# A change to a kernel

A Trainium2 kernel in raw Bass for eight cores. Each change is traced through the code before it is run; then its result is given, and at the end why.

## The inputs

From the reference program:

~~~python
kernel_name = 'mk_prb_d1_jaxref_1024_1ae2ae'
def setup_inputs(seed: int = 0):
    np.random.seed(seed)
    _w = jnp.asarray
    def _L0_attn_setup():
        import jax, jax.numpy as jnp
        import numpy as np
        D_MODEL = 1024
        NUM_HEADS = 16
        D_K = D_MODEL // NUM_HEADS
        key = jax.random.key(seed)
        ks = jax.random.split(key, 9)
        B, S = (2, 2048)
        s = 1.0 / np.sqrt(D_MODEL)
        x = jax.random.normal(ks[0], (B, S, D_MODEL), dtype=jnp.float32)
        wq = jax.random.normal(ks[1], (D_MODEL, D_MODEL), dtype=jnp.float32) * s
        wk = jax.random.normal(ks[2], (D_MODEL, D_MODEL), dtype=jnp.float32) * s
        wv = jax.random.normal(ks[3], (D_MODEL, D_MODEL), dtype=jnp.float32) * s
        wo = jax.random.normal(ks[4], (D_MODEL, D_MODEL), dtype=jnp.float32) * s
        bq = jax.random.normal(ks[5], (D_MODEL,), dtype=jnp.float32) * 0.01
        bk = jax.random.normal(ks[6], (D_MODEL,), dtype=jnp.float32) * 0.01
        bv = jax.random.normal(ks[7], (D_MODEL,), dtype=jnp.float32) * 0.01
        bo = jax.random.normal(ks[8], (D_MODEL,), dtype=jnp.float32) * 0.01
        return {'x': x, 'wq': wq, 'bq': bq, 'wk': wk, 'bk': bk, 'wv': wv, 'bv': bv, 'wo': wo, 'bo': bo}
    _L0_attn_in = _L0_attn_setup()
    def _L0_ffn_setup():
        import jax, jax.numpy as jnp
        import numpy as np
        CAPACITY_FACTOR = 0.5
        key = jax.random.key(seed)
        ks = jax.random.split(key, 5)
        B, S, D, F = (4, 4096, 1024, 4096)
        scale_in = 1.0 / np.sqrt(D)
        scale_ff = 1.0 / np.sqrt(F)
        return {'hidden_states': jax.random.normal(ks[0], (B, S, D), dtype=jnp.float32), 'w_router': jax.random.normal(ks[1], (D,), dtype=jnp.float32) * scale_in, 'W1': jax.random.normal(ks[2], (D, F), dtype=jnp.float32) * scale_in, 'b1': jnp.zeros((F,), dtype=jnp.float32), 'W2': jax.random.normal(ks[3], (F, D), dtype=jnp.float32) * scale_ff, 'b2': jnp.zeros((D,), dtype=jnp.float32)}
    _L0_ffn_in = _L0_ffn_setup()
    _d = {
        "L0_attn_x": _L0_attn_in["x"],
        "L0_attn_wq": _L0_attn_in["wq"],
        "L0_attn_bq": _L0_attn_in["bq"],
        "L0_attn_wk": _L0_attn_in["wk"],
        "L0_attn_bk": _L0_attn_in["bk"],
        "L0_attn_wv": _L0_attn_in["wv"],
        "L0_attn_bv": _L0_attn_in["bv"],
        "L0_attn_wo": _L0_attn_in["wo"],
        "L0_attn_bo": _L0_attn_in["bo"],
        "L0_ffn_w_router": _L0_ffn_in["w_router"],
        "L0_ffn_W1": _L0_ffn_in["W1"],
        "L0_ffn_b1": _L0_ffn_in["b1"],
        "L0_ffn_W2": _L0_ffn_in["W2"],
        "L0_ffn_b2": _L0_ffn_in["b2"],
    }
    _x0 = _d["L0_attn_x"]
    _d["L0_attn_x"] = jax.random.normal(jax.random.fold_in(jax.random.key(seed), 1), (32, 2048, 1024), dtype=_x0.dtype)
    del _x0
    return _d
~~~

## The kernel

This version passes the check below. Parts that the changes do not touch are left out, as marked.

~~~python
import contextlib
import numpy as np
import ml_dtypes
import concourse.bass as bass
from concourse.bass import IndirectOffsetOnAxis as IOA
import concourse.mybir as mybir
from concourse.bass_utils import run_bass_kernel_spmd
F32 = mybir.dt.float32
BF16 = mybir.dt.bfloat16
U32 = mybir.dt.uint32
AF = mybir.ActivationFunctionType
ALU = mybir.AluOpType
# ... lines 13 to 18 left out
    def up(self, event=None, n=1):
        self.count += n
        if event is not None:
            self.values[self.name, event] = self.count
        return self.handle, n
    def at(self, event):
        if self.counting:
            return self.handle, 1
        return self.handle, self.values[self.name, event]
    def name_now(self, event):
        self.values[self.name, event] = self.count
    def now(self):
        return self.handle, self.count
PAIRS = 8
CHUNKS = 4
STEPS = 8
ROWSTEPS = PAIRS * CHUNKS * STEPS
W1SLOTS = 8
# ... lines 37 to 43 stand in the diff
    units = [("xt", r, t) for t in range(8)]
# ... lines 45 to 49 left out
def out_projection(r, tiles):
    tiles = list(tiles)
    units = [("ot", r, tiles[0])]
    for i, mt in enumerate(tiles):
        if i + 1 < len(tiles):
# ... lines 55 to 68 stand in the diff
        self.R = R
# ... lines 70 to 76 stand in the diff
        for u in self.after:
            self.step[u] = self.N
        self.order = self.before + [u for f in self.fill for u in f] + self.after
# ... lines 80 to 91 stand in the diff
            return self.step[("fl", r, unit[2], 0)] + 1
# ... lines 93 to 106 stand in the diff
        credit = 0.0
        for l in range(ROWSTEPS):
# ... lines 109 to 112 left out
            while True:
# ... lines 114 to 122 left out
                elif able:
                    queue = stream
                else:
# ... lines 126 to 132 stand in the diff
                self.step[unit] = g
# ... lines 134 to 137 left out
        self.turn = {}
        self.turns = []
# ... lines 140 to 147 left out
        self.token_tiles = [u for u in self.order if u[0] in ("ot", "gt", "xt")]
        self.token_index = {u: n for n, u in enumerate(self.token_tiles)}
# ... lines 150 to 156 stand in the diff
        pool = [[] for _ in range(N + 1)]
        vec = [[] for _ in range(N + 1)]
        act = [[] for _ in range(N + 1)]
        def put(plan, s, *task):
            plan[min(max(s, 0), N)].append(task)
        for n, u in enumerate(self.token_tiles):
            if n < 16:
# ... lines 164 to 172 stand in the diff
            for ch in range(2):
                for f in range(32):
                    i = (2 * r + ch) * 32 + f
                    s = step[self.f1_unit(i - W1SLOTS)] if i >= W1SLOTS else 16 + 2 * i
                    if ch == 0 and f < W1SLOTS and r > 0:
                        s = step[("o", r - 1, 15, 1)]
# ... lines 179 to 185 stand in the diff
            if n >= WQSLOTS:
# ... lines 187 to 198 stand in the diff
                    put(sp, a - 4, "x", r + 1, t)
# ... lines 200 to 241 stand in the diff
    def f2_unit(self, i):
        return ("f2", i // 16, i // 8 % 2, i % 8, 3)
    def wq_units(self, n):
        return (("q", "k", "v")[n % 3], n // 24, n // 3 % 8, 3)
def build_program(S, D, F, R):
    values = {}
    plan = Plan(R)
    _write_program(S, D, F, R, plan, values, True)
    return _write_program(S, D, F, R, plan, values, False)
def _write_program(S, D, F, R, plan, values, counting):
    ST = S // 128
    DT = D // 128
    FT = F // 128
    SEL = S // 2
    NMS = SEL // 128
    N = plan.N
    nc = bass.Bass("TRN2", target_bir_lowering=False)
    est = contextlib.ExitStack()
    def din(name, shape, dt=F32):
        return nc.dram_tensor(name, shape, dt, kind="ExternalInput").ap()
    def scratch(name, shape, dt):
        return nc.dram_tensor(name, shape, dt, kind="Internal").ap()
    x_hbm = din("x", [R, S, D])
    out_hbm = nc.dram_tensor("out", [R, S, D], F32, kind="ExternalOutput").ap()
    wqkv_h = din("wqkv", [24, 128, D])
# ... lines 267 to 279 left out
    wqkvd = scratch("wqkvd", [24, 128, D], BF16)
# ... lines 281 to 283 left out
    xnd = [scratch(f"xnd{k}", [S, D], BF16) for k in range(2)]
    od = scratch("od", [2, S, D], BF16)
    scd = scratch("scd", [1, S], F32)
    combd = scratch("combd", [S, 2], F32)
    out_rows = out_hbm.rearrange("r s d -> (r s) d")
    def signal(name):
        return Signal(est.enter_context(nc.semaphore(name)), name, values, counting)
    def signals(name, n):
        return [signal(f"{name}{k}") for k in range(n)]
    CONST, LATE = signal("CONST"), signal("LATE")
# ... lines 294 to 308 stand in the diff
    bq_sb, bk_sb, b1_sb = sb("bq_sb", [128, DT]), sb("bk_sb", [128, DT]), sb("b1_sb", [128, FT])
    hb1 = sb("hb1", [128, FT])
    b2_sb, wr_sb = sb("b2_sb", [128, D]), sb("wr_sb", [128, D])
    id_sb = sb("id_sb", [128, 128], BF16)
    lt_sb = sb("lt_sb", [128, 128])
# ... lines 314 to 318 left out
    nm, nmr, r1p = sb("nm", [128, ST]), sb("nmr", [128, ST]), sb("r1p", [128, ST])
    r_sb, dots = sb("r_sb", [128, ST]), sb("dots", [128, ST])
    sc = sb("sc", [128, 2, ST])
    gth = sb("gth", [128, ST])
    rka, rkb, rkc = sb("rka", [128, ST]), sb("rkb", [128, ST]), sb("rkc", [128, ST])
    rk_u = sb("rk_u", [128, ST], U32)
    comb_sb = sb("comb_sb", [128, ST, 2])
# ... lines 326 to 328 left out
    wq_sb = sb("wq_sb", [128, WQSLOTS, DT, 128], BF16)
    xn_T = sb("xn_T", [128, DT, S], BF16)
    q_sb, k_sb = sb("q_sb", [128, 2, S], BF16), sb("k_sb", [128, 2, S], BF16)
# ... lines 332 to 344 stand in the diff
        bo_sb = es.enter_context(nc.sbuf_tensor("bo_sb", [128, D], F32))
        oT = es.enter_context(nc.sbuf_tensor("oT", [128, 2, DT, 128], BF16))
        ost = es.enter_context(nc.sbuf_tensor("ost", [128, 2, D], F32))
        sB = es.enter_context(nc.sbuf_tensor("sB", [128, S], F32))
        junk = es.enter_context(nc.sbuf_tensor("junk", [128, S], BF16))
    h_sb = sb("h_sb", [128, FT, 512], BF16)
    y_sb = sb("y_sb", [128, 4, D])
    w2_sb = sb("w2_sb", [128, 2, FT, 128], BF16)
    ps_s = [est.enter_context(nc.psum_tensor(f"ps_s{k}", [128, 1024], F32)) for k in range(2)]
    ps_v = est.enter_context(nc.psum_tensor("ps_v", [128, 2, 512], F32))
    with contextlib.ExitStack() as es:
        ps_t = [es.enter_context(nc.psum_tensor(f"ps_t{k}", [128, DT, 128], BF16)) for k in range(2)]
    ps_f = [est.enter_context(nc.psum_tensor(f"ps_f{k}", [128, 512], F32)) for k in range(2)]
    def step_of(g):
        return g // ROWSTEPS, g // 32 % PAIRS, g // STEPS % CHUNKS, g % STEPS
    def x_tile(r, t):
        return x0[:, t, :] if r == 0 else xst[:, t % 2, :]
# ... lines 362 to 375 stand in the diff
            return ACT.at(("out of bank", turn))
# ... lines 377 to 384 stand in the diff
            if i >= 2:
                eng.wait_ge(*VEC.at(("out of bank", plan.turn[plan.wq_units(3 * i - 4)])))
            eng.dma_start(out=bv_sb[:, i % 2, :], in_=bv_h[i % PAIRS]).then_inc(*BVL[i % 2].up(i, 16))
        def task(t):
            kind = t[0]
            if kind == "tok":
                n = t[1]
# ... lines 392 to 398 stand in the diff
                    src = xnd[u[1] % 2]
                eng.dma_start(out=tok[:, n % TOKSLOTS, :], in_=src[u[2] * 128:(u[2] + 1) * 128, :]).then_inc(*TOK[n % TOKSLOTS].up(n, 16))
            elif kind == "w1":
                i = t[1]
# ... lines 403 to 409 stand in the diff
            elif kind == "w2":
                i = t[1]
# ... lines 412 to 418 stand in the diff
                load_wq(t[1])
# ... lines 420 to 437 left out
            elif kind == "xnst":
                r, k = t[1], t[2]
                eng.wait_ge(*VEC.at(("xn", r, k)))
                if k == 0 and r > 1:
                    eng.wait_ge(*FILL.at(("gt", r - 2, NMS - 1)))
                eng.dma_start(out=xnd[r % 2][k * 128:(k + 1) * 128, :], in_=xnb[:, k % 2, :]).then_inc(*XNST[k % 2].up((r, k), 16))
                XNST[k % 2].name_now(("row", r))
            elif kind == "basest":
# ... lines 446 to 452 stand in the diff
            elif kind == "ostage":
                b = t[1]
                r, p, c, _ = step_of(b * STEPS)
                eng.wait_ge(*VEC.at(("norm", b)))
                if r > 1 and p == 0 and c < 2:
                    eng.wait_ge(*FILL.at(("ot", r - 2, ST - 1)))
# ... lines 459 to 473 stand in the diff
            elif kind == "combld":
                r = t[1]
                eng.wait_ge(*COMBW.at(r))
# ... lines 477 to 480 left out
        eng.dma_start(out=id_sb[:, :], in_=id_h).then_inc(*CONST.up("all", 16))
        for t in range(ST):
            eng.dma_start(out=x0[:, t, :], in_=x_hbm[0, t * 128:(t + 1) * 128, :]).then_inc(*X0[t].up((0, t), 16))
            if t == 4:
# ... lines 485 to 500 stand in the diff
        for sem in BASEST:
# ... lines 502 to 510 stand in the diff
            k = done[0]
            done[0] += 1
            if k >= 2:
                eng.wait_ge(*CONV[k % 2].now())
            eng.dma_start(out=out, in_=in_).then_inc(*CONV[k % 2].up(name, 16))
        def power(r, t):
            eng.wait_ge(*VEC.at(("var", r, t)))
            eng.tensor_tensor(r0[:, t:t + 1], ve[:, t:t + 1], half[:, 0:1], ALU.pow).then_inc(*POOL.up(("pow", r, t)))
        def task(t):
# ... lines 520 to 522 left out
            elif kind == "base":
# ... lines 524 to 527 left out
                eng.tensor_scalar(x_tile(r, k), x_tile(r, k), r1p[:, k:k + 1], nmr[:, k:k + 1], ALU.mult, ALU.add).then_inc(*POOL.up(("base", r, k)))
            elif kind == "gather":
                n = t[1]
# ... lines 531 to 538 stand in the diff
            elif kind == "scatter":
                r, m = t[1], t[2]
                eng.wait_ge(*VEC.at(("gated", r, m)))
                if m == 0:
                    for sem in (() if r == 0 else BASEST):
                        eng.wait_ge(*sem.at(("row", r)))
                eng.indirect_dma_start(
                    out=out_rows, out_offset=IOA(idxu[:, r % 2, m:m + 1], 0), in_=y_sb[:, m % 4, :], in_offset=None,
                    compute_op=ALU.add, element_offset=r * S * D).then_inc(*SCAT[m % 4].up((r, m // 4), 16))
# ... lines 548 to 564 stand in the diff
            elif kind == "cvwq":
                convert(("wq", t[1]), wqkvd[t[1]], wqkv_h[t[1]])
            elif kind == "cvw2":
# ... lines 568 to 584 stand in the diff
        def unit(u):
# ... lines 586 to 591 left out
            if kind in ("q", "k"):
                _, r, p, n = u
# ... lines 594 to 600 stand in the diff
                _, r, p, n = u
# ... lines 602 to 608 stand in the diff
                        mm = eng.matmul(bank[:, i * 128:(i + 1) * 128], xn_T[:, k, kt * 128:(kt + 1) * 128], wq_sb[:, w % WQSLOTS, k, :], start=(k == 0), stop=(k == DT - 1))
            elif kind in ("xt", "ot", "gt"):
# ... lines 611 to 639 stand in the diff
        def score(g):
# ... lines 641 to 671 left out
        for g in range(N):
            if g + 1 < N:
                score(g + 1)
            for u in plan.fill[g]:
                unit(u)
# ... lines 677 to 682 stand in the diff
                eng.activation(attn[:, g % 2, i].rearrange("p a q -> p (a q)"), ps_s[i][:, :], AF.Exp, scale=0.125)._wait_ge(*SCORE.at((g, i))).then_inc(*ACT.up(("exp", g, i)))
# ... lines 684 to 698 left out
        def unit(u):
            if u[0] == "f1":
                gelu(u[1], u[2], u[3])
            elif u[0] == "fl":
                gelu(u[1], u[2], 32 + 2 * u[3])
# ... lines 704 to 714 stand in the diff
        exps(0)
        for g in range(N):
            if g + 1 < N:
                exps(g + 1)
            for u in plan.fill[g]:
# ... lines 720 to 725 stand in the diff
        ACT.name_now(("xnT", 0, t))
    def vector_program(eng):
        def v(inst, event=None):
            if VEC.count:
                inst._wait_ge(*VEC.now())
            inst.then_inc(*VEC.up(event))
# ... lines 732 to 749 left out
            v(eng.tensor_scalar(r1p[:, c], r_sb[:, c], 1.0, None, ALU.add), ("r1p", r, t))
        def dot(r, t):
            c = slice(t, t + 1)
            v(eng.scalar_tensor_tensor(xnb[:, t % 2, :], x_tile(r, t), nm[:, c], wr_sb[:, :], ALU.add, ALU.mult, accum_out=dots[:, c]), ("dot", r, t))
# ... lines 754 to 782 stand in the diff
        def gated(r, m):
            v(eng.tensor_single_scalar(y_sb[:, m % 4, :], y_sb[:, m % 4, :], comb2[:, r % 2, m, 1:2], ALU.mult), ("gated", r, m))
        def hidden(r, ch, f):
            i = f % RING
# ... lines 787 to 793 stand in the diff
            v(eng.scalar_tensor_tensor(h_sb[:, f, :], gs[:, i, :], 1.0, gy[:, i, :], ALU.add, ALU.mult), ("h", r, ch, f))
# ... lines 795 to 798 left out
        def gelu(r, ch, slot, u=None):
            if slot >= 4:
                hidden(r, ch, slot - 4)
# ... lines 802 to 811 stand in the diff
                gelu(u[1], u[2], u[3], u)
# ... lines 813 to 841 left out
            elif kind == "ot":
# ... lines 843 to 854 stand in the diff
                _, r, ch, s, _ = u
                if s == 0 and r + ch > 0:
                    for sem in SCAT:
# ... lines 858 to 866 left out
            v(eng.tensor_tensor(ostg[:, b % 2].rearrange("p q (h c) -> p h q c", h=2), pv[:, :, :, 0:64], rec[:, :, :].unsqueeze(3).to_broadcast([128, 2, 4, 64]), ALU.mult), ("norm", b))
        def task(t):
# ... lines 869 to 873 left out
            elif kind == "dot0":
# ... lines 875 to 887 stand in the diff
            while units and units[0][0] != "xt":
# ... lines 889 to 909 left out
                task(t)
# ... lines 911 to 916 stand in the diff
# ... lines 917 to 922 left out
def _host_layouts(inputs, n_cores):
# ... lines 924 to 926 left out
    D, F = W1.shape
    DT, FT = D // 128, F // 128
    S = x.shape[1]
# ... lines 930 to 949 left out
    B = x.shape[0]
    R = B // n_cores
    return [dict(com, x=np.ascontiguousarray(x[c * R:(c + 1) * R]))
            for c in range(n_cores)]
def kernel(**inputs):
    x = inputs["L0_attn_x"]
    B, S, D = x.shape
    F = inputs["L0_ffn_W1"].shape[1]
# ... lines 958 to 962 left out
~~~

## The check

Each version is built for the chip and then run in the instruction-level simulator with its race detector on. The run must end, and the outputs must be finite and agree with the reference within bounds. A version can fail by a data race, a semaphore race, a deadlock, NaN or inf, wrong values, a read of memory that it has not written, or a refusal by the build. The simulator fills memory that was never written with NaN and refuses most reads of bytes that still belong to an earlier tile. The race detector takes semaphore waits and drains, with what follows from them, as order. Queue order serves between TensorE's matmuls and transposes, except in the row-tile case below; on another engine it does not order a compute instruction's write after an earlier compute instruction's read, whatever the distance. It also counts as data races, when nothing orders them, two engines on one PSUM bank and 32-partition quadrant, reads included; two matmuls from different row tiles of one tiling mode into one bank and quadrant; and two Pool instructions in which different Q7 cores both read or both write the same 16 partitions, the cores being counted from each operand's start partition. A wait on an engine's compute instruction covers its earlier compute instructions. Most reads of SBUF or PSUM bytes last written under another tensor's name are refused, padding included.

## Change 1, to the kernel above

~~~diff
--- before.py
+++ after.py
@@ -37,7 +37,7 @@
 TOKSLOTS = 3
 WQSLOTS = 4
 RING = 4
-COST = {"q": 8, "k": 8, "v": 8, "o": 8, "f1": 8, "f2": 8, "ot": 2, "gt": 2, "xt": 2, "fl": 0}
+COST = {"q": 8, "k": 8, "v": 8, "o": 8, "f1": 8, "f2": 8, "ot": 2, "gt": 2, "xt": 2, "fl": 0, "p7": 1, "o7": 1}
 def row_projections(r, p):
     return [(w, r, p, n) for w in ("q", "k", "v") for n in range(4)]
 def first_projections(r):
@@ -55,14 +55,20 @@
             units.append(("ot", r, tiles[i + 1]))
         units += [("o", r, mt, 0), ("o", r, mt, 1)]
     return units
-def feed_forward(r):
-    units = [("gt", r, m) for m in range(4)]
+def feed_forward(r, ahead):
+    head = ahead[-4:]
+    units = ahead[:-4]
+    for m in range(4):
+        units += head[m:m + 1] + [("gt", r, m)]
     for ch in range(2):
         units += [("f1", r, ch, f) for f in range(32)]
         units += [("fl", r, ch, 0), ("fl", r, ch, 1)]
         if ch == 0:
-            units += [("gt", r, m) for m in range(4, 8)]
-        units += [("f2", r, ch, s, i) for s in range(8) for i in range(4)]
+            units += [("gt", r, m) for m in range(4, 7)]
+        for s in range(8):
+            units += [("f2", r, ch, s, i) for i in range(4)]
+            if ch == 0 and s == 0:
+                units.append(("gt", r, 7))
     return units
 class Plan:
     def __init__(self, R):
@@ -70,7 +76,7 @@
         self.N = R * ROWSTEPS
         self.fill = [[] for _ in range(self.N + 1)]
         self.before = [u for u in first_projections(0)]
-        self.after = out_projection(R - 1, range(12, 16))
+        self.after = [("p7", R - 1, 3)]
         self.step = {u: -1 for u in self.before}
         for r in range(R):
             self.place_row(r)
@@ -80,12 +86,13 @@
         self.banks()
         self.loads()
     def first_ffn(self, r):
-        return r * ROWSTEPS + (37 if r == 0 else 46)
+        return r * ROWSTEPS + (36 if r == 0 else 44)
     def ready(self, unit):
         kind, r = unit[0], unit[1]
         if kind in ("ot", "o"):
-            c = unit[2] // 4
-            return r * ROWSTEPS + 224 + 8 * (c + 1) + 3
+            return self.rows_stored(r, unit[2]) + 3
+        if kind == "p7":
+            return r * ROWSTEPS + 224 + 8 * (unit[2] + 1) + 1
         if kind == "gt":
             return self.first_ffn(r) if unit[2] < 4 else 0
         if kind == "fl" and unit[3] == 1:
@@ -93,14 +100,19 @@
         if kind == "f2":
             return self.step[("f1", r, unit[2], 31)] + 2
         return 0
+    def rows_stored(self, r, mt):
+        if r == self.R - 1 and mt >= 8:
+            return r * ROWSTEPS + 192 + 8 * (mt // 4 + 1)
+        return r * ROWSTEPS + 224 + 8 * (mt // 4 + 1)
     def place_row(self, r):
         stream = []
         if r > 0:
             stream += out_projection(r - 1, range(16))
-        stream += feed_forward(r)
+        stream = feed_forward(r, stream)
         if r == self.R - 1:
-            for c in range(3):
-                stream += out_projection(r, range(4 * c, 4 * c + 4))
+            stream += out_projection(r, [12, 13, 14, 15, 8, 9, 10, 11])
+            stream += out_projection(r, range(8))
+            stream += [("p7", r, 2)] + [("o7", r, mt, n) for mt in range(8, 12) for n in range(2)]
         quota = [row_projections(r, p + 1) for p in range(PAIRS - 1)]
         quota.append(first_projections(r + 1) if r + 1 < self.R else [])
         left = sum(COST[u[0]] for part in [stream, *quota] for u in part)
@@ -126,7 +138,7 @@
                     credit = min(credit, 4.0)
                     break
                 cost = COST[queue[0][0]]
-                if cost > 0 and credit < cost / 2 and not (queue is part and l % 32 >= 28):
+                if cost > 0 and credit < cost / 2 and not (queue is part and l % 32 >= 28) and l < ROWSTEPS - 1:
                     break
                 unit = queue.pop(0)
                 self.fill[g].append(unit)
@@ -150,7 +162,7 @@
     def ln_step(self, r, t):
         return (r - 1) * ROWSTEPS + 16 + 12 * t
     def rank_step(self, r, t):
-        return r * ROWSTEPS + (13 + t if r == 0 else 4 + 2 * t)
+        return r * ROWSTEPS + (12 + t if r == 0 else 4 + 2 * t)
     def loads(self):
         N, R, step = self.N, self.R, self.step
         sp = [[] for _ in range(N + 1)]
@@ -164,9 +176,9 @@
                 continue
             s = step[self.token_tiles[n - TOKSLOTS]]
             if u[0] == "ot":
-                put(sp, max(s, u[1] * ROWSTEPS + 224 + 8 * (u[2] // 4 + 1) + 1), "tok", n)
+                put(sp, max(s, self.rows_stored(u[1], u[2]) + 1), "tok", n)
             elif u[0] == "xt":
-                put(sp, max(s, self.ln_step(u[1], u[2]) + 4), "tok", n)
+                put(sp, max(s, self.ln_step(u[1], u[2]) + 5), "tok", n)
             else:
                 put(pool, max(s, self.rank_step(u[1], 15) + 6), "gather", n)
         for r in range(R):
@@ -179,7 +191,7 @@
                     put(sp, s, "w1", i)
                 for s8 in range(8):
                     i = (2 * r + ch) * 8 + s8
-                    s = step[self.f2_unit(i - 2)] if i >= 2 else 70 + i
+                    s = step[self.f2_unit(i - 2)] if i >= 2 else 78 + i
                     put(sp, s, "w2", i)
             put(sp, step[("f1", r, 1, 31)], "wo", r)
         for n in range(R * PAIRS * 3):
@@ -187,12 +199,14 @@
                 put(sp, step[self.wq_units(n - WQSLOTS)], "wq", n)
             if n % 3 == 2 and n >= 6:
                 put(sp, step[self.wq_units(n - 6)], "bv", n // 3)
-        for g in range(0, N, STEPS):
+        for g in range(0, N - 2 * STEPS, STEPS):
             put(sp, g + STEPS, "ostage", g // STEPS)
         for r in range(R):
             put(sp, step[("f2", r, 1, 7, 3)], "bo", r)
             for mt in range(16):
                 put(pool, step[("o", r, mt, 1)] + 1, "oadd", r, mt)
+                if r == R - 1 and 8 <= mt < 12:
+                    put(pool, step[("o7", r, mt, 1)] + 1, "oadd7", r, mt)
             if r + 1 < R:
                 for t in range(16):
                     a = self.ln_step(r + 1, t)
@@ -200,42 +214,47 @@
                     put(vec, a, "stats", r + 1, t)
                     put(pool, a, "pow", r + 1, t)
                     put(vec, a + 1, "norm", r + 1, t)
-                    put(pool, a + 2, "base", r + 1, t)
-                    put(sp, a + 2, "xnst", r + 1, t)
-                    put(sp, a + 3, "basest", r + 1, t)
-                put(act, self.ln_step(r + 1, 15) + 2, "gate", r + 1)
+                    put(vec, a + 2, "xn", r + 1, t)
+                    put(pool, a + 3, "base", r + 1, t)
+                    put(sp, a + 3, "xnst", r + 1, t)
+                    put(sp, a + 4, "basest", r + 1, t)
+                a = self.ln_step(r + 1, 15)
+                put(act, a + 3, "gate", r + 1)
+                put(vec, a + 3, "turn", r + 1)
+                put(sp, a + 4, "scst", r + 1)
             k0 = self.rank_step(r, 0)
-            put(sp, k0 - 3, "scst", r)
-            put(sp, k0 - 2, "scld", r)
+            put(sp, k0 - (2 if r == 0 else 4), "scld", r)
             for t in range(16):
                 put(vec, self.rank_step(r, t), "rank", r, t)
+                put(pool, self.rank_step(r, t), "comb", r, t)
             k1 = self.rank_step(r, 15)
-            put(vec, k1 + 1, "place", r)
-            put(pool, k1 + 1, "comb", r)
-            put(sp, k1 + 4, "combld", r)
+            put(sp, k1 + 2, "combld", r)
             put(vec, k1 + 5, "index", r)
             for ch in range(2):
                 g = step[("f2", r, ch, 7, 3)]
                 for i in range(4):
-                    put(vec, g + 1, "gated", r, 4 * ch + i)
-                    put(pool, g + 2, "scatter", r, 4 * ch + i)
+                    put(vec, g + 1 + i, "gated", r, 4 * ch + i)
+                    put(pool, g + 2 + i, "scatter", r, 4 * ch + i)
         for t in range(16):
             put(vec, t // 2, "dot0", t)
             put(pool, t // 2 + 1, "base", 0, t)
             put(sp, t // 2 + 2, "basest", 0, t)
         put(act, 9, "gate", 0)
+        put(vec, 8, "turn", 0)
+        put(sp, 9, "scst", 0)
         for k in range(16):
             put(pool, 1 + 3 * k, "cvw1", k)
         for n in range(6, 24):
             put(pool, step[self.wq_units(n - WQSLOTS)] - 10, "cvwq", n)
+        for n in range(4):
+            put(pool, 140 + 4 * n, "cvwq", n)
         for s8 in range(8):
             put(pool, 50 + 6 * s8, "cvw2", s8)
         put(pool, 150, "cvwo", 0)
-        rank = {"pow": 0, "gather": 1, "scatter": 2, "oadd": 2, "comb": 3, "cvw1": 4, "cvwq": 4, "cvw2": 4, "cvwo": 4, "base": 5,
+        rank = {"pow": 0, "gather": 1, "scatter": 2, "oadd": 2, "oadd7": 3, "comb": 3, "cvw1": 4, "cvwq": 4, "cvw2": 4, "cvwo": 4, "base": 5,
                 "tok": 0, "w1": 1, "w2": 1, "wq": 1, "bv": 1, "wo": 1, "bo": 1, "x": 2, "ostage": 3, "scst": 2, "scld": 2, "combld": 2, "xnst": 4, "basest": 4}
         for tasks in sp + pool:
             tasks.sort(key=lambda t: rank[t[0]])
-        sp[N].sort(key=lambda t: t[0] == "tok")
         self.sp, self.pool, self.vec, self.act = sp, pool, vec, act
     def f1_unit(self, i):
         return ("f1", i // 64, i // 32 % 2, i % 32)
@@ -294,15 +313,15 @@
     CONV = signals("CONV", 2)
     X0 = signals("X0", 16)
     XLD, BASEST, XNST = signals("XLD", 2), signals("BASEST", 2), signals("XNST", 2)
-    BASE0, XN0 = signal("BASE0"), signals("XN0", TOKSLOTS)
+    BASE0, XN0 = signals("BASE0", 2), signal("XN0")
     TOK, GATH = signals("TOK", TOKSLOTS), signals("GATH", TOKSLOTS)
-    WQL, BVL = signals("WQL", WQSLOTS), signals("BVL", 2)
+    WQ0, WQL, BVL = signals("WQ0", WQSLOTS), signals("WQL", WQSLOTS), signals("BVL", 2)
     W1L, W2L = signals("W1L", W1SLOTS), signals("W2L", 2)
     WOL, BOL = signal("WOL"), signal("BOL")
     OSTG = signals("OSTG", 2)
-    OADD, SCAT = signals("OADD", 2), signals("SCAT", 4)
+    OADD, OADD7, SCAT = signals("OADD", 2), signal("OADD7"), signals("SCAT", 4)
     SCST, SCLD, COMBW, COMBR = signal("SCST"), signal("SCLD"), signal("COMBW"), signal("COMBR")
-    FILL, SCORE, VALUE = signal("FILL"), signal("SCORE"), signal("VALUE")
+    FILL, SCORE, VALUE, END = signal("FILL"), signal("SCORE"), signal("VALUE"), signal("END")
     ACT, VEC, POOL = signal("ACT"), signal("VEC"), signal("POOL")
     def sb(name, shape, dt=F32):
         return est.enter_context(nc.sbuf_tensor(name, shape, dt))
@@ -332,13 +351,17 @@
     v_sb = sb("v_sb", [128, 2, ST, 2, 66], BF16)
     attn = sb("attn", [128, 2, 2, 2, 512], BF16)
     ostg = sb("ostg", [128, 2, 4, 128], BF16)
+    with nc.sbuf_tensor("xn0", [128, ST, D], BF16) as xn0:
+        pass
     w1_sb = sb("w1_sb", [128, W1SLOTS, DT, 128], BF16)
     wo_sb = w1_sb[:, :, :, :].rearrange("p k a b -> p k (a b)")
+    gy, gs = sb("gy", [128, RING, 512]), sb("gs", [128, RING, 512])
     xst = sb("xst", [128, 2, D])
+    with nc.sbuf_tensor("s16", [2 * ST, 128], F32) as s16:
+        pass
     xnb = sb("xnb", [128, 2, D], BF16)
     tok = sb("tok", [128, TOKSLOTS, D], BF16)
     xng_T = sb("xng_T", [128, DT, 512], BF16)
-    gy, gs = sb("gy", [128, RING, 512]), sb("gs", [128, RING, 512])
     with nc.sbuf_tensor("x0", [128, ST, D], F32) as x0:
         pass
     with contextlib.ExitStack() as es:
@@ -362,14 +385,24 @@
     def landed_x(r, t):
         return X0[t].at((r, t)) if r == 0 else XLD[t % 2].at((r, t))
     def stored_base(r, t):
-        return BASE0.at("all") if r == 0 else BASEST[t % 2].at((r, t))
+        return BASE0[t // 8].at("all") if r == 0 else BASEST[t % 2].at((r, t))
     def wq_index(r, p, w):
         return (r * PAIRS + p) * 3 + w
-    conversions = [("wq", n) for n in range(6)]
+    conversions = [("wq", n) for n in range(4, 6)]
     for tasks in plan.pool:
         conversions += [(t[0][2:], t[1]) for t in tasks if t[0] in ("cvw1", "cvwq", "cvw2", "cvwo")]
     def converted(kind, n):
         return CONV[conversions.index((kind, n)) % 2].at((kind, n))
+    def end_bank(q):
+        if q < 2:
+            return [ps_s[q][:, 0:512], ps_s[q][:, 512:1024]]
+        if q == 2:
+            return [ps_v[:, 0, :], ps_v[:, 1, :]]
+        return [ps_f[(len(plan.turns) + n) % 2][:, :] for n in range(2)]
+    def end_tile(q):
+        return (gy, gs)[q % 2][:, q // 2 * 2:q // 2 * 2 + 2, :].rearrange("p a c -> p (a c)")
+    def weights_there(w):
+        return WQ0[w].at(w) if w < WQSLOTS else WQL[w % WQSLOTS].at(w)
     def emptied(turn):
         u = plan.turns[turn]
         if u[0] == "xt" and u[1] == 0:
@@ -377,8 +410,7 @@
         return VEC.at(("out of bank", turn))
     def sync_program(eng):
         def load_wq(n):
-            if n >= WQSLOTS:
-                eng.wait_ge(*FILL.at(plan.wq_units(n - WQSLOTS)))
+            eng.wait_ge(*FILL.at(plan.wq_units(n - WQSLOTS)))
             eng.wait_ge(*converted("wq", n % 24))
             eng.dma_start(out=wq_sb[:, n % WQSLOTS].rearrange("p k m -> p (k m)"), in_=wqkvd[n % 24]).then_inc(*WQL[n % WQSLOTS].up(n, 16))
         def load_bv(i):
@@ -392,7 +424,7 @@
                 u = plan.token_tiles[n]
                 eng.wait_ge(*FILL.at(plan.token_tiles[n - TOKSLOTS]))
                 if u[0] == "ot":
-                    eng.wait_ge(*OSTG[u[2] // 4 % 2].at((u[1] * PAIRS + 7) * CHUNKS + u[2] // 4))
+                    eng.wait_ge(*OSTG[u[2] // 4 % 2].at(plan.rows_stored(u[1], u[2]) // STEPS - 1))
                     src = od[u[1] % 2]
                 else:
                     eng.wait_ge(*XNST[u[2] % 2].at((u[1], u[2])))
@@ -403,7 +435,9 @@
                 f = i % 32
                 if i >= W1SLOTS:
                     eng.wait_ge(*FILL.at(plan.f1_unit(i - W1SLOTS)))
-                if i % 64 < W1SLOTS and i >= 64:
+                if i < W1SLOTS:
+                    eng.wait_ge(*XN0.at("all"))
+                elif i % 64 < W1SLOTS:
                     eng.wait_ge(*FILL.at(("o", i // 64 - 1, 15, 1)))
                 eng.wait_ge(*converted("w1", f // 2))
                 eng.dma_start(out=w1_sb[:, i % W1SLOTS].rearrange("p k m -> p (k m)"), in_=w1d[f]).then_inc(*W1L[i % W1SLOTS].up(i, 16))
@@ -412,7 +446,7 @@
                 if i >= 2:
                     eng.wait_ge(*FILL.at(plan.f2_unit(i - 2)))
                 else:
-                    eng.wait_ge(*BASE0.at("all"))
+                    eng.wait_ge(*BASE0[1].at("all"))
                 eng.wait_ge(*converted("w2", i % 8))
                 eng.dma_start(out=w2_sb[:, i % 2].rearrange("p f c -> p (f c)"), in_=w2d[i % 8]).then_inc(*W2L[i % 2].up(i, 16))
             elif kind == "wq":
@@ -446,7 +480,7 @@
                 r, k = t[1], t[2]
                 eng.wait_ge(*POOL.at(("base", r, k)))
                 if r == 0:
-                    eng.dma_start(out=out_hbm[r, k * 128:(k + 1) * 128, :], in_=x0[:, k, :]).then_inc(*BASE0.up("all", 16))
+                    eng.dma_start(out=out_hbm[r, k * 128:(k + 1) * 128, :], in_=x0[:, k, :]).then_inc(*BASE0[k // 8].up("all", 16))
                 else:
                     eng.dma_start(out=out_hbm[r, k * 128:(k + 1) * 128, :], in_=xst[:, k % 2, :]).then_inc(*BASEST[k % 2].up((r, k), 16))
                     BASEST[k % 2].name_now(("row", r))
@@ -459,15 +493,15 @@
                 eng.dma_start(out=od[r % 2, c * 512:(c + 1) * 512, p * 128:(p + 1) * 128].rearrange("(q p) d -> p q d", p=128), in_=ostg[:, b % 2]).then_inc(*OSTG[b % 2].up(b, 16))
             elif kind == "scst":
                 r = t[1]
-                eng.wait_ge(*VEC.at(("score", r)))
+                eng.wait_ge(*VEC.at(("turned", r)))
                 if r > 0:
                     eng.wait_ge(*SCLD.at(r - 1))
-                eng.dma_start(out=scd[0].rearrange("(t p) -> p t", p=128), in_=sc[:, r % 2, :], allow_slow_non_contiguous=True).then_inc(*SCST.up(r, 16))
+                eng.dma_start(out=scd[0].rearrange("(t p) -> t p", p=128), in_=s16[r % 2 * ST:(r % 2 + 1) * ST, :]).then_inc(*SCST.up(r, 16))
             elif kind == "scld":
                 r = t[1]
                 eng.wait_ge(*SCST.at(r))
                 if r == 0:
-                    eng.wait_ge(*BASE0.at("all"))
+                    eng.wait_ge(*BASE0[0].at("all"))
                 else:
                     eng.wait_ge(*FILL.at(("f2", r - 1, 1, 7, 3)))
                 eng.dma_start(out=sB[:, :], in_=scd[0].partition_broadcast(128)).then_inc(*SCLD.up(r, 16))
@@ -485,16 +519,13 @@
                 for dst, src in ((bq_sb, bq_h), (bk_sb, bk_h), (b1_sb, b1_h)):
                     eng.dma_start(out=dst[:, :], in_=src).then_inc(*CONST.up("all", 16))
                 load_bv(0)
-        for n in range(WQSLOTS):
-            load_wq(n)
         for dst, src in ((wr_sb, wr_h), (b2_sb, b2_h), (lt_sb, lt_h)):
             eng.dma_start(out=dst[:, :], in_=src).then_inc(*LATE.up("all", 16))
         eng.dma_start(out=comb_sb[:, :, 0:1], in_=tok_h.unsqueeze(2), allow_slow_non_contiguous=True).then_inc(*LATE.up("all", 16))
         load_bv(1)
         for t in range(ST):
             eng.wait_ge(*ACT.at(("xn0", t)))
-            eng.dma_start(out=xnd[0][t * 128:(t + 1) * 128, :], in_=tok[:, t % TOKSLOTS, :]).then_inc(*XN0[t % TOKSLOTS].up(t, 16))
-            XN0[t % TOKSLOTS].name_now(("row", 0))
+            eng.dma_start(out=xnd[0][t * 128:(t + 1) * 128, :], in_=xn0[:, t, :]).then_inc(*XN0.up("all", 16))
         for g in range(N + 1):
             for t in plan.sp[g]:
                 task(t)
@@ -502,9 +533,11 @@
             eng.wait_ge(*sem.at(("row", R - 1)))
         for sem in SCAT:
             eng.wait_ge(*sem.at((R - 1, 1)))
-        for mt in (ST - 2, ST - 1):
+        for mt in (6, 7):
             eng.wait_ge(*OADD[mt % 2].at((R - 1, mt)))
-        eng.wait_ge(*BASE0.at("all"))
+        eng.wait_ge(*OADD7.at("all"))
+        for sem in BASE0:
+            eng.wait_ge(*sem.at("all"))
     def pool_program(eng):
         done = [0]
         def convert(name, out, in_):
@@ -531,8 +564,11 @@
                 _, r, m = plan.token_tiles[n]
                 eng.wait_ge(*VEC.at(("index", r)))
                 eng.wait_ge(*FILL.at(plan.token_tiles[n - TOKSLOTS]))
-                for sem in (XN0 if r == 0 else XNST):
-                    eng.wait_ge(*sem.at(("row", r)))
+                if r == 0:
+                    eng.wait_ge(*XN0.at("all"))
+                else:
+                    for sem in XNST:
+                        eng.wait_ge(*sem.at(("row", r)))
                 eng.indirect_dma_start(
                     out=tok[:, n % TOKSLOTS, :], out_offset=None, in_=xnd[r % 2],
                     in_offset=IOA(idxu[:, r % 2, m:m + 1], 0)).then_inc(*GATH[n % TOKSLOTS].up(n, 16))
@@ -548,17 +584,21 @@
             elif kind == "oadd":
                 r, mt = t[1], t[2]
                 eng.wait_ge(*VEC.at(("ost", r, mt, 1)))
-                if mt == 0:
+                if mt == 0 or r == R - 1:
                     for sem in SCAT:
                         eng.wait_ge(*sem.at((r, 1)))
                 eng.dma_start(out=out_hbm[r, mt * 128:(mt + 1) * 128, :], in_=ost[:, mt % 2, :], accum_op=ALU.add).then_inc(*OADD[mt % 2].up((r, mt), 16))
+            elif kind == "oadd7":
+                r, mt = t[1], t[2]
+                eng.wait_ge(*VEC.at(("last part", r, mt, 1)))
+                eng.wait_ge(*OADD[mt % 2].at((r, mt)))
+                eng.dma_start(out=out_hbm[r, mt * 128:(mt + 1) * 128, :], in_=y_sb[:, mt % 4, :], accum_op=ALU.add).then_inc(*OADD7.up("all", 16))
             elif kind == "comb":
-                r = t[1]
-                eng.wait_ge(*VEC.at(("comb", r)))
-                if r > 0:
+                r, k = t[1], t[2]
+                eng.wait_ge(*VEC.at(("rank", r, k)))
+                if r > 0 and k == 0:
                     eng.wait_ge(*COMBR.at(r - 1))
-                for k in range(ST):
-                    eng.indirect_dma_start(out=combd, out_offset=IOA(rk_u[:, k:k + 1], 0), in_=comb_sb[:, k, :], in_offset=None).then_inc(*COMBW.up(r, 16))
+                eng.indirect_dma_start(out=combd, out_offset=IOA(rk_u[:, k:k + 1], 0), in_=comb_sb[:, k, :], in_offset=None).then_inc(*COMBW.up(r, 16))
             elif kind == "cvw1":
                 k = t[1]
                 convert(("w1", k), w1d[2 * k:2 * k + 2].rearrange("f p m -> (f p) m"), w1_h[2 * k:2 * k + 2].rearrange("f p m -> (f p) m"))
@@ -568,17 +608,24 @@
                 convert(("w2", t[1]), w2d[t[1]], w2_h[t[1]])
             elif kind == "cvwo":
                 convert(("wo", 0), wod, wo_h)
-        for n in range(3):
-            convert(("wq", n), wqkvd[n], wqkv_h[n])
+        for n in range(WQSLOTS):
+            eng.dma_start(out=wq_sb[:, n].rearrange("p k m -> p (k m)"), in_=wqkv_h[n]).then_inc(*WQ0[n].up(n, 16))
         for t in range(ST):
             power(0, t)
-            if t in (4, 6, 8):
-                n = 3 + (t - 4) // 2
+            if t in (8, 10):
+                n = 4 + (t - 8) // 2
                 convert(("wq", n), wqkvd[n], wqkv_h[n])
         for g in range(N + 1):
             for t in plan.pool[g]:
                 task(t)
+        for q in range(4):
+            mt = 12 + q
+            eng.wait_ge(*(VEC if q % 2 == 0 else ACT).at(("end", q)))
+            eng.wait_ge(*OADD[mt % 2].at((R - 1, mt)))
+            eng.dma_start(out=out_hbm[R - 1, mt * 128:(mt + 1) * 128, :], in_=end_tile(q), accum_op=ALU.add).then_inc(*OADD7.up("all", 16))
     def tensor_program(eng):
+        def heads_of(u):
+            return DT - 1 if u[1] == R - 1 and u[2] >= 8 else DT
         def bank_free(u):
             if plan.turn[u] >= 2:
                 eng.wait_ge(*emptied(plan.turn[u] - 2))
@@ -594,7 +641,8 @@
                 w = wq_index(r, p, 0 if kind == "q" else 1)
                 if p == 0:
                     eng.wait_ge(*(ACT if r == 0 else VEC).at(("xnT", r, 4 * n + 3)))
-                eng.wait_ge(*WQL[w % WQSLOTS].at(w))
+                if n == 0:
+                    eng.wait_ge(*weights_there(w))
                 for k in range(DT):
                     mm = eng.matmul(bank[:, :], wq_sb[:, w % WQSLOTS, k, :], xn_T[:, k, n * 512:(n + 1) * 512], start=(k == 0), stop=(k == DT - 1))
             elif kind == "v":
@@ -602,7 +650,8 @@
                 w = wq_index(r, p, 2)
                 if p == 0:
                     eng.wait_ge(*(ACT if r == 0 else VEC).at(("xnT", r, 4 * n + 3)))
-                eng.wait_ge(*WQL[w % WQSLOTS].at(w))
+                if n == 0:
+                    eng.wait_ge(*weights_there(w))
                 for i in range(4):
                     kt = 4 * n + i
                     for k in range(DT):
@@ -611,29 +660,48 @@
                 n = plan.token_index[u]
                 if n < 16:
                     eng.wait_ge(*ACT.at(("xn0", n)))
+                    src = xn0[:, n, :]
                 else:
                     eng.wait_ge(*(GATH if kind == "gt" else TOK)[n % TOKSLOTS].at(n))
+                    src = tok[:, n % TOKSLOTS, :]
                 tb = ps_t[plan.turn[u] % 2]
-                for k in range(DT):
-                    mm = eng.transpose(tb[:, k, :], tok[:, n % TOKSLOTS, k * 128:(k + 1) * 128], id_sb[:, :])
+                for k in range(heads_of(u) if kind == "ot" else DT):
+                    mm = eng.transpose(tb[:, k, :], src[:, k * 128:(k + 1) * 128], id_sb[:, :])
+            elif kind == "p7":
+                _, r, c = u
+                b = (r * PAIRS + PAIRS - 1) * CHUNKS + c
+                eng.wait_ge(*VEC.at(("norm", b)))
+                tb = ps_t[plan.turn[u] % 2]
+                for q in range(4):
+                    mm = eng.transpose(tb[:, q, :], ostg[:, b % 2, q, :], id_sb[:, :])
+            elif kind == "o7":
+                _, r, mt, n = u
+                if mt % 4 == 0 and n == 0:
+                    eng.wait_ge(*VEC.at(("oT7", r, mt // 4)))
+                mm = eng.matmul(bank[:, :], oT[:, mt // 4 % 2, mt % 4, :], wo_sb[:, DT - 1, n * 512:(n + 1) * 512], start=True, stop=True)
             elif kind == "o":
                 _, r, mt, n = u
-                eng.wait_ge(*WOL.at(r))
-                eng.wait_ge(*VEC.at(("oT", r, mt)))
-                for k in range(DT):
-                    mm = eng.matmul(bank[:, :], oT[:, mt % 2, k, :], wo_sb[:, k, n * 512:(n + 1) * 512], start=(k == 0), stop=(k == DT - 1))
+                if n == 0:
+                    eng.wait_ge(*WOL.at(r))
+                    eng.wait_ge(*VEC.at(("oT", r, mt)))
+                heads = heads_of(u)
+                for k in range(heads):
+                    mm = eng.matmul(bank[:, :], oT[:, mt % 2, k, :], wo_sb[:, k, n * 512:(n + 1) * 512], start=(k == 0), stop=(k == heads - 1))
             elif kind == "f1":
                 _, r, ch, f = u
                 i = (2 * r + ch) * 32 + f
-                eng.wait_ge(*VEC.at(("xngT", r, 4 * ch + 3)))
+                if f == 0:
+                    eng.wait_ge(*VEC.at(("xngT", r, 4 * ch + 3)))
                 eng.wait_ge(*W1L[i % W1SLOTS].at(i))
                 for k in range(DT):
                     mm = eng.matmul(bank[:, :], w1_sb[:, i % W1SLOTS, k, :], xng_T[:, k, :], start=(k == 0), stop=(k == DT - 1))
             else:
                 _, r, ch, s, i = u
                 n = (2 * r + ch) * 8 + s
-                eng.wait_ge(*VEC.at(("h", r, ch, 31)))
-                eng.wait_ge(*W2L[n % 2].at(n))
+                if s == 0 and i == 0:
+                    eng.wait_ge(*VEC.at(("h", r, ch, 31)))
+                if i == 0:
+                    eng.wait_ge(*W2L[n % 2].at(n))
                 for f in range(FT):
                     mm = eng.matmul(bank[:, i * 128:(i + 1) * 128], h_sb[:, f, i * 128:(i + 1) * 128], w2_sb[:, n % 2, f, :], start=(f == 0), stop=(f == FT - 1))
             mm.then_inc(*FILL.up(u))
@@ -677,6 +745,13 @@
             value(g)
         for u in plan.after:
             unit(u)
+        eng.wait_ge(*VEC.at(("oT7", R - 1, 3)))
+        for q in range(4):
+            for n in range(2):
+                if q == 3:
+                    eng.wait_ge(*emptied(len(plan.turns) - 2 + n))
+                mm = eng.matmul(end_bank(q)[n], oT[:, 1, q, :], wo_sb[:, DT - 1, n * 512:(n + 1) * 512], start=True, stop=True)
+            mm.then_inc(*END.up(q))
     def scalar_program(eng):
         def exps(g):
             for i in range(2):
@@ -704,11 +779,8 @@
                 gelu(u[1], u[2], 33 + 2 * u[3])
         eng.wait_ge(*CONST.at("all"))
         for t in range(ST):
-            if t >= TOKSLOTS:
-                eng.wait_ge(*FILL.at(("xt", 0, t - TOKSLOTS)))
-                eng.wait_ge(*XN0[t % TOKSLOTS].at(t - TOKSLOTS))
             eng.wait_ge(*X0[t].at((0, t)))
-            eng.activation(tok[:, t % TOKSLOTS, :], x0[:, t, :], AF.Identity, bias=nmr[:, t:t + 1], scale=r_sb[:, t:t + 1])._wait_ge(*VEC.at(("r1p", 0, t))).then_inc(*ACT.up(("xn0", t)))
+            eng.activation(xn0[:, t, :], x0[:, t, :], AF.Identity, bias=nmr[:, t:t + 1], scale=r_sb[:, t:t + 1])._wait_ge(*VEC.at(("r1p", 0, t))).then_inc(*ACT.up(("xn0", t)))
             if t > 0:
                 empty0(eng, t - 1)
         empty0(eng, ST - 1)
@@ -720,6 +792,10 @@
                 unit(u)
             for kind, r in plan.act[g]:
                 eng.activation(gth[:, :], sc[:, r % 2, :], AF.Tanh, scale=0.5)._wait_ge(*VEC.at(("score", r))).then_inc(*ACT.up(("gate", r)))
+        eng.activation(end_tile(1), ps_s[1][:, :], AF.Identity)._wait_ge(*END.at(1)).then_inc(*ACT.up(("end", 1)))
+        eng.wait_ge(*END.at(3))
+        for n in range(2):
+            eng.activation(end_tile(3)[:, n * 512:(n + 1) * 512], end_bank(3)[n], AF.Identity).then_inc(*ACT.up(("end", 3)))
     def empty0(eng, t):
         turn = plan.turn["xt", 0, t]
         eng.activation(xn_T[:, :, t * 128:(t + 1) * 128], ps_t[turn % 2][:, :, :], AF.Identity)._wait_ge(*FILL.at(("xt", 0, t))).then_inc(*ACT.up(("out of bank", turn)))
@@ -754,29 +830,35 @@
             v(eng.tensor_mul(sc[:, r % 2, c], dots[:, c], r_sb[:, c]), ("score", r))
         def norm_rows(r, t):
             scale(r, t)
+            if t == 0 and r > 1:
+                eng.wait_ge(*SCST.at(r - 1))
             if t >= 2:
                 eng.wait_ge(*XNST[t % 2].at((r, t - 2)))
             elif r > 1:
                 eng.wait_ge(*XNST[t % 2].at((r - 1, ST - 2 + t)))
             dot(r, t)
+        def normed(r, t):
             v(eng.tensor_scalar(xnb[:, t % 2, :], x_tile(r, t), r_sb[:, t:t + 1], nmr[:, t:t + 1], ALU.mult, ALU.add), ("xn", r, t))
             VEC.name_now(("dot", r, t))
+        def turn_scores(r):
+            if r > 0:
+                eng.wait_ge(*XNST[0].at((r, ST - 2)))
+            for b in range(4):
+                v(eng.transpose(s16[:, 32 * b:32 * b + 32], sc[32 * b:32 * b + 32, :, :].rearrange("p a t -> p (a t)")), ("turned", r))
         def rank(r, t):
             own = sc[:, r % 2, t:t + 1]
+            c = slice(t, t + 1)
             if t == 0:
+                eng.wait_ge(*ACT.at(("gate", r)))
+                if r > 0:
+                    eng.wait_ge(*COMBW.at(r - 1))
+                v(eng.tensor_scalar(comb_sb[:, :, 1:2], gth[:, :].unsqueeze(2), 0.5, 0.5, ALU.mult, ALU.add))
                 eng.wait_ge(*SCLD.at(r))
             else:
-                v(eng.tensor_scalar(junk[:, 0:128 * t], sB[:, 0:128 * t], own, 0.0, ALU.is_ge, ALU.add, accum_out=rka[:, t:t + 1]))
-            v(eng.tensor_scalar(junk[:, 128 * t:S], sB[:, 128 * t:S], own, 0.0, ALU.is_gt, ALU.add, accum_out=rkb[:, t:t + 1]))
-            v(eng.scalar_tensor_tensor(junk[:, 0:128], sB[:, 128 * t:128 * t + 128], own, lt_sb[:, :], ALU.is_equal, ALU.mult, accum_out=rkc[:, t:t + 1]), ("rank", r, t))
-        def place(r):
-            v(eng.tensor_add(rkc[:, :], rkc[:, :], rkb[:, :]))
-            v(eng.tensor_add(rkc[:, 1:ST], rkc[:, 1:ST], rka[:, 1:ST]))
-            if r > 0:
-                eng.wait_ge(*COMBW.at(r - 1))
-            v(eng.tensor_copy(rk_u[:, :], rkc[:, :]))
-            eng.wait_ge(*ACT.at(("gate", r)))
-            v(eng.tensor_scalar(comb_sb[:, :, 1:2], gth[:, :].unsqueeze(2), 0.5, 0.5, ALU.mult, ALU.add), ("comb", r))
+                v(eng.tensor_scalar(junk[:, 0:128 * t], sB[:, 0:128 * t], own, 0.0, ALU.is_ge, ALU.add, accum_out=rka[:, c]))
+            v(eng.tensor_scalar(junk[:, 128 * t:S], sB[:, 128 * t:S], own, 0.0, ALU.is_gt, ALU.add, accum_out=rkb[:, c]))
+            v(eng.scalar_tensor_tensor(junk[:, 0:128], sB[:, 128 * t:128 * t + 128], own, lt_sb[:, :], ALU.is_equal, ALU.mult, accum_out=rkc[:, c]))
+            v(eng.scalar_tensor_tensor(rk_u[:, c], rka[:, c], rkb[:, c], rkc[:, c], ALU.add, ALU.add), ("rank", r, t))
         def index(r):
             eng.wait_ge(*COMBR.at(r))
             v(eng.tensor_copy(idxu[:, r % 2, :], comb2[:, r % 2, :, 0:1].rearrange("p k c -> p (k c)")), ("index", r))
@@ -787,7 +869,8 @@
             eng.wait_ge(*ACT.at(("tanh", r, ch, f)))
             if ch == 0 and f == 0:
                 if r == 0:
-                    eng.wait_ge(*BASE0.at("all"))
+                    for sem in BASE0:
+                        eng.wait_ge(*sem.at("all"))
                 else:
                     for mt in (ST - 2, ST - 1):
                         eng.wait_ge(*OADD[mt % 2].at((r - 1, mt)))
@@ -802,10 +885,14 @@
             if u is not None:
                 turn = plan.turn[u]
                 eng.wait_ge(*FILL.at(u))
+                if r == 0 and ch == 0 and slot == 0:
+                    eng.wait_ge(*XN0.at("all"))
                 v(eng.tensor_scalar(gy[:, slot % RING, :], ps_f[turn % 2][:, :], 0.5, hb1[:, slot:slot + 1], ALU.mult, ALU.add), ("y", r, ch, slot))
                 VEC.name_now(("out of bank", turn))
             if 2 <= slot <= 33:
                 inner(r, ch, slot - 2)
+        def tiles_o(r):
+            return [u[2] for u in plan.order if u[0] == "ot" and u[1] == r]
         def unit(u):
             kind = u[0]
             if kind == "f1":
@@ -843,12 +930,24 @@
                 _, r, mt = u
                 v(eng.tensor_copy(oT[:, mt % 2], ps_t[turn % 2][:, :, :]), out)
                 VEC.name_now(("oT", r, mt))
+            elif kind == "p7":
+                _, r, c = u
+                v(eng.tensor_copy(oT[:, c % 2, 0:4], ps_t[turn % 2][:, 0:4, :]), out)
+                VEC.name_now(("oT7", r, c))
+            elif kind == "o7":
+                _, r, mt, n = u
+                if mt % 4 == 0 and n == 0:
+                    for sem in SCAT:
+                        eng.wait_ge(*sem.at((r, 1)))
+                v(eng.tensor_copy(y_sb[:, mt % 4, n * 512:(n + 1) * 512], bank[:, :]), out)
+                VEC.name_now(("last part", r, mt, n))
             elif kind == "o":
                 _, r, mt, n = u
-                if mt == 0 and n == 0:
+                if n == 0:
                     eng.wait_ge(*BOL.at(r))
-                if n == 0 and mt >= 2:
-                    eng.wait_ge(*OADD[mt % 2].at((r, mt - 2)))
+                    i = tiles_o(r).index(mt)
+                    if i >= 2:
+                        eng.wait_ge(*OADD[mt % 2].at((r, tiles_o(r)[i - 2])))
                 v(eng.tensor_add(ost[:, mt % 2, n * 512:(n + 1) * 512], bank[:, :], bo_sb[:, n * 512:(n + 1) * 512]), out)
                 VEC.name_now(("ost", r, mt, n))
             else:
@@ -875,13 +974,17 @@
                 dot(0, t[1])
             elif kind == "rank":
                 rank(t[1], t[2])
-            elif kind == "place":
-                place(t[1])
+            elif kind == "xn":
+                normed(t[1], t[2])
+            elif kind == "turn":
+                turn_scores(t[1])
             elif kind == "index":
                 index(t[1])
             elif kind == "gated":
                 gated(t[1], t[2])
         v(eng.memset(half[:, :], -0.5))
+        v(eng.memset(sc[:, :, :], 0.0))
+        v(eng.memset(rka[:, :], 0.0))
         v(eng.memset(v_sb[:, :, :, :, 64:65], 1.0), "ones")
         units = list(plan.before)
         def projections0():
@@ -911,6 +1014,10 @@
         divide(N // STEPS - 1)
         for u in plan.after:
             unit(u)
+        eng.wait_ge(*END.at(0))
+        v(eng.tensor_copy(end_tile(0), ps_s[0][:, :]), ("end", 0))
+        eng.wait_ge(*END.at(2))
+        v(eng.tensor_copy(end_tile(2), ps_v[:, :, :].rearrange("p a c -> p (a c)")), ("end", 2))
     with nc.Block() as blk:
         blk.sync(sync_program)
         blk.gpsimd(pool_program)
~~~

### Trace

1. The hunks, in order.
- COST, `feed_forward(r, ahead)`, `Plan`: new units `p7` and `o7`, new last-row order 12..15, 8..11, 0..7, `gt` interleaved with the previous row's `o` units, and `rows_stored`.
- `loads`: `xn`, `turn` and per-tile `comb` tasks; the last two `ostage` tasks dropped; `oadd7` added; gated and scatter tasks spread out.
- Signals: `BASE0` pair, single `XN0`, new `WQ0`, `OADD7`, `END`.
- SBUF: `xn0` overlays `w1_sb`, `gy`, `gs`; `s16` overlays `xnb`.
- Sync and Pool programs: waits for the overlays, first weights cast straight into `wq_sb`, end adds.
- Tensor: transposes limited by `heads_of`, `p7`, `o7`, four end tiles in `ps_s`, `ps_v`, `ps_f`.
- Scalar and vector: `xn0` writes, end evacuations, score transposes, fused `rk_u`, SCAT and XN0 waits.

2. `xn0` is 16*1024*2 = 32 KiB per partition. Over it lie `w1_sb` (8*8*128*2 = 16 KiB), `gy` (8 KiB) and `gs` (8 KiB), an exact fit. Could a w1 load overwrite `xn0` while TensorE still transposes it? For i < 8 the load waits `XN0.at("all")`, which covers the stores. The load sits at SP step 16 or later, and `ostage` 0 at step 8 waits `VEC.at(("norm", 0))`. That norm follows value matmuls issued after every unit of `before`, the `xt` transposes included. A wait on an engine's compute instruction covers its earlier compute instructions, so this is ordered. `gy` slot 0 waits `XN0.at("all")` and `FILL.at(u)`; `gs` follows from it.

3. `s16` is 512 bytes on partitions 0 to 31, at the start of `xnb[:, 0]`. Four `eng.transpose` calls take `sc[32b:32b+32]`, 32 by 32, to `s16[:, 32b:32b+32]`. The Trainium skill's Vector page gives that engine 32x32 block transposes, and there is one SBUF input. `sc` is memset, so the unused half is not NaN. Row 0: `turn` at step 8 comes after the `dot0` tasks of steps 0 to 7. Row 1: does `dot(1,0)`, at step 17, overwrite `s16` before `scst` has read it? `rank(0,0)` at step 12 waits SCLD 0, whose load waited SCST 0; ordered. For later rows `XNST[0].at((r, 14))` protects the pending `xnb` store.

4. `rank`: `rka` is memset, so column 0 is 0 when `rk_u[:, 0]` is formed. Each column is chained through VEC. Rewriting `rk_u` and `comb_sb` comes after `COMBW.at(r - 1)` in t == 0. `comb` k waits `("rank", r, k)`, and `combld` waits the total COMBW count. This holds.

5. `BASE0[0]` covers x0 tiles 0 to 7, 32 KiB, which holds `sB` (offset 16 to 24 KiB) and `h_sb`. `BASE0[1]` covers `y_sb` and `w2_sb`. `scld` waits the first, `w2` the second, and `hidden` both. The split is sound.

6. First weights: the Pool DMA casts `wqkv_h[n]` into `wq_sb`; casting is allowed from that queue. `weights_there` picks WQ0 for w < 4. The conversion list starts with 4 and 5, matching the two early `convert` calls.

7. Last row, R = 32/8 = 4, r = 3. For mt = 8, `rows_stored` gives 768+216, and //8 -1 gives 122, which is pair 6, chunk 2. The wait is thus on the last stored pair. The pair-7 columns in `od[1]` hold row 1's finite values, so the token load reads written DRAM. `ostage` ends at block 125, and blocks 126 and 127 stay in `ostg` for `p7`.

8. Transposes of those tiles. TensorE: `for k in range(heads_of(u) if kind == "ot" else DT)`, where `heads_of` returns `DT - 1 if u[1] == R - 1 and u[2] >= 8`. So for mt 8 to 15, `tb[:, 0..6, :]` is written, bytes 0 to 1791 of each partition, and `tb[:, 7, :]`, bytes 1792 to 2047, is not. Does the reader shrink too? The vector branch is unchanged: `v(eng.tensor_copy(oT[:, mt % 2], ps_t[turn % 2][:, :, :]), out)`. It reads all eight blocks, while the new `p7` branch reads only `[:, 0:4, :]`.

9. What lies in those 256 bytes? `ps_t` is allocated in an ExitStack that closes, then `ps_f` is allocated: `[128, DT, 128]` BF16 is 2048 bytes and `[128, 512]` F32 is 2048 bytes, the same two banks. The units f1, f2, q, k, v and o write `ps_f`, full width. In the last row `stream += out_projection(r, [12, 13, ...])` comes after `feed_forward`, whose tail is the f2 units of chunk 1. Each turn uses bank turn % 2, so `ot` 12 enters a bank whose occupant two turns earlier was an f2 unit or a projection, both in `ps_f`. Block 7 therefore still carries bytes last written under `ps_f`. Later tiles meet the same: the sequence ot12, ot13, o12/0, o12/1, ot14 puts `ot` 14 two turns after an `o` unit.

10. Would anything rewrite block 7 first? The transposes write only the bytes of their own outputs, and no memset of `ps_t` is printed. Arithmetic would not suffer: `o` loops over `range(heads)`, 7, so `oT` block 7 is never multiplied. The read itself is still made through the name `ps_t`, and the check refuses most reads of bytes last written under another tensor's name.

11. The end tiles: `end_bank(3)` uses turns len and len+1, and `emptied(len-2+n)` clears the right occupants. `ps_s` is free once the exps are consumed, and `ps_v` after the last norm, which `p7` waited for. ACT and VEC read different banks. `gs` is overwritten by ACT only after END 1, which follows `oT7`. `y_sb` for `o7` waits all SCAT, and `oadd7` waits the main add. SP's closing waits on mt 6 and 7 match the new order. No fault here.

12. Weighing: overlays and semaphores close. The remaining fault is the full-width copy of a bank with one block left from `ps_f`, reached on every schedule at `ot` 12 of row 3. Nothing earlier was found to fail. The forecast is a refused read of another tensor's bytes in PSUM; the only doubt is whether the refusal reaches that aliasing.

Verdict before the run: it reads memory that it has not written, or goes out of bounds (chance of passing: 10 in 100).

### Result

The version deadlocked.

~~~text
DeadlockException: Deadlock detected!
simulate(): machine quiescent with 17 timeline(s) still parked — deadlock:
  core 0 I-15142: parked on SemWait { wait: SyncWait { sync_type: semaphore, id: 175, ant_name: Some("VEC"), wait_mode: sem_ge_imm, wait_value: Some(1078), wait_reg: None }, receive_overhead_ns: 12 }
  core 0 I-2765: parked on SemWait { wait: SyncWait { sync_type: semaphore, id: 165, ant_name: Some("SCAT3"), wait_mode: sem_ge_imm, wait_value: Some(32), wait_reg: None }, receive_overhead_ns: 8 }
  core 0 I-49501: parked on SemWait { wait: SyncWait { sync_type: semaphore, id: 171, ant_name: Some("SCORE"), wait_mode: sem_ge_imm, wait_value: Some(541), wait_reg: None }, receive_overhead_ns: 8 }
[cut]
~~~

## Trying a fix

Core 0 has a waiter on SCAT3 for 32, row 0's second increment of 16, `SCAT[3]` at `(0, 1)`. The waiter is likely Pool in `oadd` for row 0, tile 0; the listing is cut and names no engine. The change puts `scatter` m = 7 at g + 5, g being the step of `("f2", r, 1, 7, 3)`, but leaves `oadd` at `step[("o", r, mt, 1)] + 1`. At equal step and rank 2, `oadd` was put first and sorts first. Pool then waits for a scatter that it issues only afterwards; VEC 1078 and SCORE 541 likely follow. A repair must plan every `oadd` after the last scatter, in the last row too; moving `oadd` keeps the spread. Step 8's separate fault, the full-width `ot` copy in row 3, lies later and is mended too.

~~~diff
--- before.py
+++ after.py
@@ -205,5 +205,5 @@
             put(sp, step[("f2", r, 1, 7, 3)], "bo", r)
             for mt in range(16):
-                put(pool, step[("o", r, mt, 1)] + 1, "oadd", r, mt)
+                put(pool, max(step[("o", r, mt, 1)] + 1, step[("f2", r, 1, 7, 3)] + 6), "oadd", r, mt)
                 if r == R - 1 and 8 <= mt < 12:
                     put(pool, step[("o7", r, mt, 1)] + 1, "oadd7", r, mt)
@@ -929,5 +929,6 @@
             elif kind == "ot":
                 _, r, mt = u
-                v(eng.tensor_copy(oT[:, mt % 2], ps_t[turn % 2][:, :, :]), out)
+                heads = DT - 1 if r == R - 1 and mt >= 8 else DT
+                v(eng.tensor_copy(oT[:, mt % 2, 0:heads], ps_t[turn % 2][:, 0:heads, :]), out)
                 VEC.name_now(("oT", r, mt))
             elif kind == "p7":
~~~

Scatter 7 is planned at g + 5 and every `oadd` at g + 6 or later, so Pool issues all four scatters before it waits for them. The copy reads only the seven blocks that were transposed. The risk is the vector engine reaching the third output tile, which waits for the first `oadd`, before its last `gated` at g + 4; the stream's pace makes that unlikely. Faults in row 3 that the deadlock hid weigh more. Chance of passing: 66 in 100.

The patched version passed the check.

The run confirms that no wait stays parked and the values agree; the patched version was not run on a chip. It cures the deadlock by plan order and keeps the spread scatters. It gives up the earliest step for an `oadd`: g + 6 leaves g + 5 free of a tie without touching `rank`, where an `oadd` rank above the scatter's would settle the tie alone. The narrower copy was not tested alone, so its need is not proven.

## Why change 1 failed

The deciding rule comes from the code: Pool runs its planned tasks in list order, so it cannot pass a wait whose increment it issues only later. Before the change all four scatters of a chunk stood at g + 2, ahead of the `oadd` tasks. A chip would hang too; the Trainium skill's page on debugging hangs names unsatisfiable semaphore waits as a cause.

The trace in hindsight. Step 1 listed "gated and scatter tasks spread out", but no later step visited it. Step 11's "`y_sb` for `o7` waits all SCAT" is true, but it concerns the vector engine's wait in row 3. No step placed the scatters against the `oadd` waits in the Pool list, so step 12's "overlays and semaphores close" is false. Its "reached on every schedule" is false too, since this schedule stopped before row 3.

The printed code gave the warning. Row 0's last f2 can be flushed as late as step 255 by `l < ROWSTEPS - 1`, which would put scatter 7 at 260. Row 1 starts with `ot`, `ot`, `o`, `o`, cost 20, at roughly 8 per step, so `oadd` falls within a few steps of 256, close to that scatter, and at an equal step equal ranks keep `oadd` first. The exact steps rest on placement lines that are left out, but the message fits the tie. `oadd` waits on SCAT0 to SCAT3 in order and stopped only at SCAT3, so scatter 6, planned at g + 4, had been issued. An `oadd` planned at g + 4 would have sorted before it and stopped at SCAT2.

The finding of steps 8 to 10 lies in row 3, which the failing run never reached, so no run showed the refusal. By the check's rule it looks like a real second fault. The patched version does not have it: `0:heads` limits the copy to the blocks that the transposes wrote.

To carry over. When a change delays tasks in a per-step plan, place each delayed increment against every wait on it in the same engine's list, including the sort rank and insertion order at an equal step, and check that no wait on another engine closes a cycle with it.
